# A change to a kernel

A Trainium2 kernel in raw Bass. Each change is traced through the code before it is run; then its result is given, and at the end why.

## The inputs

The reference program's inputs, by name, type and shape:

~~~text
x: float32 [4, 1024, 256]
ctx_1024: float32 [4, 154, 256]
mask_1x1xSxS2_bk0: bool [1, 1, 1024, 154]
L0_xattn_Wq: float32 [256, 256]
L0_xattn_Wk: float32 [256, 256]
L0_xattn_Wv: float32 [256, 256]
L0_xattn_Wo: float32 [256, 256]
L0_xattn_bo: float32 [256]
L0_ffn_weight: float32 [256, 256]
L0_ffn_bias: float32 [256]
~~~

## The kernel

This version passes the check below. Parts that the changes do not touch are left out, as marked.

~~~python
from contextlib import ExitStack
import concourse.bass as bass
from concourse import mybir
ALU = mybir.AluOpType
ACT = mybir.ActivationFunctionType
X = mybir.AxisListType.X
XY = mybir.AxisListType.XY
F32 = mybir.dt.float32
F16 = mybir.dt.float16
BF16 = mybir.dt.bfloat16
F8 = mybir.dt.float8e4
I32 = mybir.dt.int32
U8 = mybir.dt.uint8
RMAX = bass.bass_isa.ReduceOp.max
P = 128
H = 16
DK = 16
NP = H // 2
G = H // 4
T = 4
R = P * T
LW = 32
KR = 97 + H
KM = 97
NEG = -60000.0
EPS = 1e-5
RS = 64.0
SB = 2
MB = 3
ZX = 10
ZX_0 = 10
ZC = 14
LAG = 3
NU = T * NP
EARLY = 26
WITH = (1, 2, 3, 2, 1, 2, 1, 3, 1, 2, 3, 2, 5, 2, 2, 0, 0, 0, 0, 0)
WITH_0 = (0, 0, 2, 2, 2, 2, 2, 3, 2, 2, 3, 2, 5, 3, 2, 0, 0, 0, 0, 0)
MZ = 15
CH = 5
NC = G * CH
def units(with_z, z, part=0, parts=1):
    lo, n = sum(with_z[:z]), with_z[z]
    return range(lo + n * part // parts, lo + n * (part + 1) // parts)
def at(k, per, plus=0):
    return k[0] * (2 * per) + (k[1] * per + plus)
def ahead(k, d):
    n = k[1] + d
    return (k[0] + n // 2, n % 2)
def first(k, d=0):
    return isinstance(k[0], int) and 2 * k[0] + k[1] - d < 0
def xattn_ffn(nc, x, ctx, mask, wq, wk, wv, wo, bo, wf, bf, out):
    B, S, D = x.shape
    SK = ctx.shape[1]
    C = D // P
    L = SK - P
    KP = P + LW
    CT = SK // 2
    NB = B * S // R
    VB = H * LW + G * P
    ST = S // R
# ... lines 61 to 64 left out
    q_dram = nc.dram_tensor("q_dram", (2, 2, D, R), F16, kind="Internal").ap()
    k_dram = nc.dram_tensor("k_dram", (2, D, B * KP), F16, kind="Internal").ap()
    s_dram = nc.dram_tensor("s_dram", (H * R,), F32, kind="Internal").ap()
    r_dram = nc.dram_tensor("r_dram", (2, H * R), F16, kind="Internal").ap()
    with ExitStack() as stack:
        def sb(name, shape, dt):
            return stack.enter_context(nc.sbuf_tensor(name, shape, dt))
        def sem(name):
            return stack.enter_context(nc.semaphore(name))
# ... lines 74 to 110 left out
        m_t = sb("m_t", [H, R], F16)
        p_t = sb("p_t", [P, 2, CH, R], F32)
        o_t = sb("o_t", [P, 2, G, R], F32)
        sums = sb("sums", [P, R * H // P], F32)
# ... lines 115 to 133 left out
        NW = C * D
# ... lines 135 to 146 left out
        ps = stack.enter_context(nc.psum_tensor("ps", [P, 8, 512], F32))
        SC, OB, MX, GP = 0, SB, SB + 1, SB + 1 + MB
# ... lines 149 to 207 left out
        exp_done = sem("exp_done")
        pv_done = sem("pv_done")
        ot_out = sem("ot_out")
# ... lines 211 to 237 left out
        LAST = (B - 1, 1)
        block = stack.enter_context(nc.Block())
        @block.sync
        def _(sp):
            def load_x_a(k):
                if not first(k, 2):
                    sp.wait_ge(xn_ready, at(k, 1, -1))
                sp.sem_inc(past_sp, 1)
                sp.dma_start(x_a[:, k[1]], x_rows[bass.ds(at(k, 1), 1)].rearrange("s p t c -> p (s t) c")
                             ).then_inc(x_a_in[k[1]], 16)
            def send_q(k):
                sp.wait_ge(qhi_out, at(k, C, C))
                sp.wait_ge(qlo_out, at(k, C, C))
                for n, part in enumerate((q_hi, q_lo)):
                    sp.dma_start(q_dram[k[1], n].rearrange("(c p) r -> p c r", p=P), part[:]).then_inc(q_sent, 16)
            def stack_q(k, half):
                sp.wait_ge(q_sent, at(k, 32, 32))
                if not first(k, 2):
                    sp.sem_inc(past_sp, 1)
                    sp.wait_ge(sc_done, at(k, NC, (half - 3) * NC // 2))
                for n, part in enumerate((0, 0, 1)):
                    sp.dma_start(q_st[32 * n:32 * n + 32, k[1], 4 * half:4 * half + 4],
                                 q_dram[k[1], part].rearrange("(p d) r -> d p r", d=32)[:, 4 * half:4 * half + 4]
                                 ).then_inc(q_stacked[k[1]][half], 16)
            def stack_m(k):
                sp.wait_ge(mt_out, at(k, 1, 1))
                sp.dma_start(q_st[KM:KR, k[1]], m_t[:, None, :].to_broadcast([H, NP, R])).then_inc(m_stacked[k[1]], 16)
            def outputs(k, g):
                sp.wait_ge(ot_out, at(k, G, g + 1))
                if g == 0 and not first(k, 2):
                    sp.sem_inc(past_sp, 1)
                    sp.wait_ge(at_ready, at(k, C, -C))
                sp.dma_start(a_raw[64 * (g % 2):64 * (g % 2) + 64, k[1], g // 2], o_t[0:P:2, k[1], g]
                             ).then_inc(a_in[k[1]], 16)
            def gather_sums(k):
                sp.wait_ge(ot_out, at(k, G, G))
                sp.dma_start(s_dram.rearrange("(g i r) -> i g r", i=4, r=R), o_t[1:P:32, k[1]]
                             ).then_inc(sums_sent, 16)
                sp.wait_ge(sums_sent, at(k, 16, 16))
                if not first(k, 1):
                    sp.sem_inc(past_sp, 1)
                    sp.wait_ge(recip, at(k, 1))
                sp.dma_start(sums[:, :], s_dram.rearrange("(p w) -> p w", p=P)).then_inc(sums_in, 16)
            def send_reciprocals(k):
                sp.wait_ge(rs_split, at(k, 2, 2))
                sp.dma_start(r_dram.rearrange("i (p w) -> p i w", p=P), rs_16[:]).then_inc(rs_sent, 16)
                sp.wait_ge(rs_sent, at(k, 16, 16))
                if not first(k, 1):
                    sp.sem_inc(past_sp, 1)
                    sp.wait_ge(rs_spread, at(k, C))
                sp.dma_start(rs_row[:, :], r_dram.rearrange("i (h r) -> (i h) r", r=R)).then_inc(rsrow_in, 16)
            def keys_of(b):
                return k_all[:].rearrange("r p s b k -> r (p s) (b k)")[:, :, bass.ds(b * KP, KP)]
            def half_of(keys, half):
                return keys[:, NP * half:NP * half + NP]
            def k_max_for(b, half):
                sp.dma_start(half_of(k_max[:].rearrange("r p s k -> r (p s) k"), half), half_of(keys_of(b), half)
                             ).then_inc(kmax_in[half], 16)
            def k_now_for(b, half):
                sp.dma_start(half_of(k_now[:].rearrange("r p s k -> r (p s) k"), half), half_of(keys_of(b), half)
                             ).then_inc(know_in[half], 16)
            def v_now_for(b, half):
                W = VB // 4
                sp.dma_start(v_now[:].rearrange("p (m n) -> p m n", m=2)[:, :, W * half:W * half + W],
                             v_all[:].rearrange("p b (m n) -> p (b m) n", m=2)[:, bass.ds(b * 2, 2),
                                                                              W * half:W * half + W]
                             ).then_inc(vnow_in[half], 16)
# ... lines 305 to 365 left out
            def step(k, more=2, back=True):
                j, n, a = ahead(k, -1), ahead(k, 1), ahead(k, 2)
                if more > 1 and not first(k, 2):
                    load_x_a(a)
                if more > 0 and not first(k, 1):
                    stack_q(n, 1)
                if back and k[1] == 0:
                    sp.wait_ge(sc_done, at(k, NC))
                    sp.sem_inc(past_sp, 1)
                    k_now_for(k[0], 1)
                if back:
                    outputs(j, 3)
                    gather_sums(j)
                if back and k[1] == 0:
                    sp.wait_ge(pv_done, at(k, G))
                    sp.sem_inc(past_sp, 1)
                    v_now_for(k[0], 1)
                outputs(k, 0)
                if back:
                    send_reciprocals(j)
                if more > 1 and k[1] == 0:
                    sp.wait_ge(max_done, at(n, NU, NU // 2))
                    sp.sem_inc(past_sp, 1)
                    k_max_for(a[0], 0)
                if more > 0 and k[1] == 1:
                    sp.wait_ge(sc_done, at(k, NC, NC // 2))
                    sp.sem_inc(past_sp, 1)
                    k_now_for(n[0], 0)
                if more > 1:
                    send_q(a)
                outputs(k, 1)
                if more > 0 and k[1] == 1:
                    sp.wait_ge(pv_done, at(k, G, G // 2))
                    sp.sem_inc(past_sp, 1)
                    v_now_for(n[0], 0)
                if more > 0:
                    stack_m(n)
                if more > 1:
                    stack_q(a, 0)
                if more > 1 and k[1] == 0:
                    sp.wait_ge(max_done, at(n, NU, NU))
                    sp.sem_inc(past_sp, 1)
                    k_max_for(a[0], 1)
                outputs(k, 2)
# ... lines 410 to 451 left out
            def load_x_c(k):
                if not first(k, 2):
                    pool.wait_ge(xbo_ready, at(k, 1, -1))
                    pool.sem_inc(past_pool, 1)
                pool.dma_start(x_c[:, k[1]], x_rows[bass.ds(at(k, 1), 1)].rearrange("s p t c -> p (s t) c")
                               ).then_inc(x_c_in[k[1]], 16)
            def residual(k):
                pool.wait_ge(bias_in, 32)
                pool.wait_ge(x_c_in[k[1]], at((k[0], 0), 8, 16))
                if not first(k, 1):
                    pool.wait_ge(x1_ready, at(k, C))
                nc.gpsimd.tensor_tensor(x_bo[:], x_c[:, k[1]], bo_all[:, None, :].to_broadcast([P, T, D]),
                                        ALU.add).then_inc(xbo_ready, 1)
            def ln_c(k):
                pool.wait_ge(lnc_stats, at(k, 1, 1))
                if not first(k, 1):
                    pool.wait_ge(xq_ready, at(k, T))
                nc.gpsimd.tensor_tensor(rs_c[:, 0], ve_c[:, 0], half[:, :], ALU.pow).then_inc(lnc_pool, 1)
                pool.wait_ge(lnc_pool, at(k, 2, 1))
                nc.gpsimd.tensor_tensor(rs_c[:, 1], rs_c[:, 0], ve_c[:, 1], ALU.mult).then_inc(lnc_pool, 1)
            def add_bias(k):
                pool.wait_ge(x1_ready, at(k, C, C))
                if not first(k, 1):
                    pool.wait_ge(y_ready, at(k, 1, 1))
                nc.gpsimd.tensor_tensor(x1_bf[:], x1[:], bf_all[:, None, :].to_broadcast([P, T, D]), ALU.add
                                        ).then_inc(x1bf_ready, 1)
            def finish(k):
                pool.wait_ge(x1bf_ready, at(k, 1, 1))
                pool.wait_ge(ff_out, at(k, C, C))
                nc.gpsimd.tensor_tensor(y[:, k[1]], x1_bf[:], ff[:], ALU.add).then_inc(y_ready, 1)
                pool.wait_ge(y_ready, at(k, 1, 2))
                pool.sem_inc(past_pool, 1)
                pool.dma_start(out_rows[bass.ds(at(k, 1), 1)].rearrange("s p t c -> p (s t) c"), y[:, k[1]]
                               ).then_inc(stored[k[1]], 16)
# ... lines 486 to 506 left out
            def step(k, more=2, back=2):
                if more > 1:
                    ln_a(ahead(k, 2))
                load_x_c(k)
                if back > 1:
                    finish(ahead(k, -2))
                if back > 0:
                    residual(ahead(k, -1))
                    ln_c(ahead(k, -1))
                    add_bias(ahead(k, -1))
                if back > 1:
                    i = ahead(k, -2)
                    pool.wait_ge(stored[i[1]], at((i[0], 0), 8, 16))
# ... lines 520 to 533 left out
        def _(act):
# ... lines 535 to 539 left out
            def evacuate(n, dst, src):
                act.wait_ge(pro_pe, n)
                nc.scalar.activation(dst, src, ACT.Copy).then_inc(pro_act, 1)
            def weight_out(n, i, bank):
                evacuate(n, w_t[:, i].rearrange("p c n -> p (c n)"), ps[:, bank])
# ... lines 545 to 557 left out
            def x_transposed(k):
                for c in range(C):
                    act.wait_ge(xt_done, at(k, C, c + 1))
                    if not first(k, 1) and c == 0:
                        act.wait_ge(q_done, at(k, C))
                    nc.scalar.activation(xn_t[:, c], ps[:, GP + c], ACT.Copy).then_inc(xt_out, 1)
            def q_high(k, c):
                act.wait_ge(q_done, at(k, C, c + 1))
                if not first(k, 1) and c == 0:
                    act.wait_ge(q_sent, at(k, 32))
                nc.scalar.activation(q_hi[:, c], ps[:, GP + c], ACT.Copy).then_inc(qhi_out, 1)
            def max_transposed(k):
                act.wait_ge(mt_done, at(k, 1, 1))
                if not first(k, 1):
                    j = ahead(k, -1)
                    act.wait_ge(m_stacked[j[1]], at((j[0], 0), 8, 16))
                nc.scalar.activation(m_t[:, :], ps[0:H, MX + NU % MB], ACT.Copy).then_inc(mt_out, 1)
            def exps(k, n):
                g = n // CH
                if n % CH == 0 and (not first(k, 1) or g >= 2):
                    act.wait_ge(pv_done, at(k, G, g - 1))
                act.wait_ge(sc_done, at(k, NC, n + 1))
                nc.scalar.activation(p_t[:, g % 2, n % CH], ps[:, SC + n % SB], ACT.Exp, scale=DK ** -0.5
                                     ).then_inc(exp_done, 1)
            def heads_out(k, g):
                act.wait_ge(pv_done, at(k, G, g + 1))
                if g == 0 and not first(k, 2):
                    act.wait_ge(a_in[k[1]], at((k[0], 0), 8 * G))
                    act.wait_ge(sums_sent, at(k, 16, -16))
                nc.scalar.activation(o_t[:, k[1], g], ps[:, OB], ACT.Copy).then_inc(ot_out, 1)
            def quantised_transposed(k):
                for c in range(C):
                    act.wait_ge(xqt_done, at(k, C, c + 1))
                    nc.scalar.activation(xq_t[:, c], ps[:, GP + c], ACT.Copy).then_inc(xqt_out, 1)
            def layer_out(k):
                for u in range(C):
                    act.wait_ge(ff_done, at(k, C, u + 1))
                    if not first(k, 1) and u == 0:
                        act.wait_ge(y_ready, at(k, 1, 1))
                    nc.scalar.activation(ff[:, 2 * u:2 * u + 2].rearrange("p t c -> p (t c)"), ps[:, GP + u],
                                         ACT.Copy).then_inc(ff_out, 1)
            def quantise(k, t):
                if t == 0:
                    act.wait_ge(lnc_pool, at(k, 2, 2))
                    act.sem_inc(past_act, 1)
                nc.scalar.activation(xq[:, t], x1[:, t], ACT.Identity, bias=rs_c[:, 1, t:t + 1],
                                     scale=rs_c[:, 0, t:t + 1], saturate=False).then_inc(xq_ready, 1)
# ... lines 605 to 627 left out
            def step(k, more=2, back=2):
                i, j, n, a = ahead(k, -2), ahead(k, -1), ahead(k, 1), ahead(k, 2)
                zx = ZX if back > 1 else ZX_0
                for z in range(NC):
                    exps(k, z)
                    if z == 2 and back == 1 and first(k, 2):
                        act.wait_ge(wf_done, 1)
                        nc.scalar.activation(wf_t[:].rearrange("p c n -> p (c n)"), wf_ps, ACT.Copy
                                             ).then_inc(wf_out, 1)
                    if z == 1 and back == 0:
                        act.wait_ge(mhalf_stacked, 16)
                        max_transposed(k)
                    if z == 2 and back > 0:
                        heads_out(j, G - 1)
                    if z in (0, 1, 2, 3) and back > 1:
                        quantise(i, z)
                    if z == 5 and more > 0 and back > 1:
                        quantised_transposed(i)
                    if z == 7 and more > 0 and back > 1:
                        layer_out(i)
                    if z % CH == 2 and z > CH and more > 0:
                        heads_out(k, z // CH - 1)
                    if z == zx and more > 1:
                        x_transposed(a)
                    if z in (zx + 2, zx + 3) and more > 1:
                        q_high(a, z - zx - 2)
                    if z == MZ and more > 0:
                        max_transposed(n)
# ... lines 656 to 672 left out
        def _(dve):
            def row_stats(src, stats, done, t):
                nc.vector.bn_stats(stats[:, t], src[:, t]).then_inc(done, 1)
            def row_moments(k, stats, mv, done):
                for t in range(T):
                    dve.wait_ge(done, at(k, 2 * T, t + 1))
                    dve.sem_inc(past_dve, 1)
                    nc.vector.bn_aggr(mv[:, t], stats[:, t]).then_inc(done, 1)
                dve.wait_ge(done, at(k, 2 * T, 2 * T))
            def stats_a(k, t):
                if t == 0:
                    dve.wait_ge(x_a_in[k[1]], at((k[0], 0), 8, 16))
                row_stats(x_a[:, k[1]], st_a, lna_dve, t)
            def moments_a(k):
                row_moments(k, st_a, mv_a, lna_dve)
                if not first(k, 1):
                    dve.wait_ge(lna_pool, at(k, 3))
                nc.vector.tensor_scalar(ve_a[:, 0], mv_a[:, :, 1], EPS, None, ALU.add)
                nc.vector.tensor_scalar(ve_a[:, 1], mv_a[:, :, 0], -1.0, None, ALU.mult
                                        ).then_inc(lna_stats, 1)
            def q_low(k, c):
                dve.wait_ge(qhi_out, at(k, C, c + 1))
                if not first(k, 1) and c == 0:
                    dve.wait_ge(q_sent, at(k, 32))
                nc.vector.tensor_tensor(q_lo[:, c], ps[:, GP + c], q_hi[:, c], ALU.subtract
                                        ).then_inc(qlo_out, 1)
            def maxima(k, u):
                if u == 0 and not first(k, 1):
                    dve.wait_ge(mt_done, at(k, 1))
                p, t = u // T, u % T
                dve.wait_ge(max_done, at(k, NU, u + 1))
                nc.vector.tensor_reduce(m_neg[:, t, 2 * p:2 * p + 2],
                                        ps[:, MX + u % MB, 0:2 * SK].rearrange("p (s k) -> p s k", s=2),
                                        X, ALU.max, negate=True).then_inc(max_red, 1)
            def reciprocals(k):
                dve.wait_ge(sums_in, at(k, 16, 16))
                nc.vector.reciprocal(rsum[:, :], sums[:, :]).then_inc(recip, 1)
                dve.wait_ge(recip, at(k, 1, 1))
                if not first(k, 1):
                    dve.wait_ge(rs_sent, at(k, 16))
                nc.vector.tensor_copy(rs_16[:, 0], rsum[:, :]).then_inc(rs_split, 1)
                dve.wait_ge(rs_split, at(k, 2, 1))
                nc.vector.tensor_tensor(rs_16[:, 1], rsum[:, :], rs_16[:, 0], ALU.subtract).then_inc(rs_split, 1)
            def normalise(k):
                dve.wait_ge(a_in[k[1]], at((k[0], 0), 8 * G, 16 * G))
                if not first(k, 1):
                    dve.wait_ge(wo_done, at(k, C))
                for c in range(C):
                    dve.wait_ge(rs_spread, at(k, C, c + 1))
                    nc.vector.tensor_tensor(a_t[:, c], ps[:, GP + c], a_raw[:, k[1], c], ALU.mult
                                            ).then_inc(at_ready, 1)
            def add_residual(k, u):
                dve.wait_ge(xbo_ready, at(k, 1, 1))
                dve.wait_ge(wo_done, at(k, C, u + 1))
                if u == 0 and not first(k, 1):
                    dve.wait_ge(x1bf_ready, at(k, 1))
                nc.vector.tensor_tensor(x1[:, 2 * u:2 * u + 2].rearrange("p t c -> p (t c)"), ps[:, GP + u],
                                        x_bo[:, 2 * u:2 * u + 2].rearrange("p t c -> p (t c)"), ALU.add
                                        ).then_inc(x1_ready, 1)
            def stats_c(k, t):
                if t % 2 == 0:
                    dve.wait_ge(x1_ready, at(k, C, t // 2 + 1))
                    dve.sem_inc(past_dve, 1)
                row_stats(x1, st_c, lnc_dve, t)
            def moments_c(k):
                row_moments(k, st_c, mv_c, lnc_dve)
                if not first(k, 1):
                    dve.wait_ge(lnc_pool, at(k, 2))
                nc.vector.tensor_scalar(ve_c[:, 0], mv_c[:, :, 1], EPS, None, ALU.add)
                nc.vector.tensor_scalar(ve_c[:, 1], mv_c[:, :, 0], -1.0, None, ALU.mult
                                        ).then_inc(lnc_stats, 1)
# ... lines 744 to 807 left out
            def step(k, more=2, back=2):
                j, n, a = ahead(k, -1), ahead(k, 1), ahead(k, 2)
                zx = ZX if back > 1 else ZX_0
                for z in range(NC):
                    if z == 0 and not back:
                        for u in range(EARLY, NU):
                            maxima(k, u)
                    for u in units(WITH if back > 1 else WITH_0, z) if more > 0 else ():
                        maxima(n, u)
                    zs = zx - 8 if back > 1 else 0
                    if zs <= z < zs + T and more > 1:
                        stats_a(a, z - zs)
                        if z == zs + T - 1:
                            moments_a(a)
                    if z == 8 and back:
                        reciprocals(j)
                    if z in (zx + 2, zx + 3) and more > 1:
                        q_low(a, z - zx - 2)
                    if z == ZC and back and more > 0:
                        normalise(j)
                    if z in (ZC + 1, ZC + 2) and back and more > 0:
                        u = z - ZC - 1
                        add_residual(j, u)
                        for t in (2 * u, 2 * u + 1):
                            stats_c(j, t)
                    if z == ZC + 3 and back and more > 0:
                        moments_c(j)
# ... lines 835 to 840 left out
            def heads_out(g):
                dve.wait_ge(pv_done, G * (NB - 1) + g + 1)
                if g == 0:
                    dve.wait_ge(a_in[1], 16 * G * (B - 1))
                    dve.wait_ge(sums_sent, 16 * (NB - 2))
                nc.vector.tensor_copy(o_t[:, 1, g], ps[:, OB]).then_inc(ot_out, 1)
# ... lines 847 to 870 left out
            dve.wait_ge(lnc_pool, 2 * NB)
            dve.wait_ge(xqt_done, C * (NB - 1))
            for t in range(T // 2, T):
                nc.vector.tensor_scalar(xq[:, t], x1[:, t], rs_c[:, 0, t:t + 1], rs_c[:, 1, t:t + 1], ALU.mult, ALU.add,
                                        saturate=False).then_inc(xq_ready, 1)
            dve.wait_ge(x1bf_ready, NB)
            for u in range(C):
                dve.wait_ge(ff_out, C * (NB - 1) + u + 1)
                nc.vector.tensor_tensor(y[:, 1, 2 * u:2 * u + 2], x1_bf[:, 2 * u:2 * u + 2], ff[:, 2 * u:2 * u + 2],
                                        ALU.add).then_inc(y_last, 1)
        @block.tensor
        def _(pe):
            pe.wait_ge(pool_const, 3)
            def transpose_weight(i, bank):
                pe.wait_ge(w_in[i], 16)
                for c in range(C):
                    for o in range(C):
                        last = nc.tensor.transpose(ps[:, bank, c * D + o * P:c * D + o * P + P],
                                                   w_raw[:, i, o, c * P:c * P + P], ident[:, :])
                last.then_inc(pro_pe, 1)
            pe.wait_ge(ctx_in_s, 16)
            for n in range(4):
                c, s = n // 2, n % 2
                for t in range(4):
                    last = nc.tensor.transpose(ps[:, 1 + n, t * CT:(t + 1) * CT],
                                               ctx_in[:, 4 * s + t, c * P:c * P + P], ident[0:CT, 0:CT])
                last.then_inc(pro_pe, 1)
            transpose_weight(1, 0)
            transpose_weight(0, 5)
            def transpose_x(k):
                pe.wait_ge(xn_ready, at(k, 1, 1))
                if not first(k, 4):
                    pe.wait_ge(ff_out, at(k, C, -3 * C))
                elif not first(k, 3):
                    pe.wait_ge(wf_out, 1)
                elif not first(k, 1):
                    pe.wait_ge(qlo_out, at(k, C))
                for c in range(C):
                    for t in range(T):
                        last = nc.tensor.transpose(ps[:, GP + c, t * P:t * P + P],
                                                   xn[:, t, c * P:c * P + P], ident[:, :])
                    last.then_inc(xt_done, 1)
            def project_q(k, c, parts=(0, 1)):
                if c == 0 and 0 in parts:
                    pe.wait_ge(xt_out, at(k, C, C))
                if c == 0 and first(k, 1):
                    pe.wait_ge(pro_act, 6)
                for i in parts:
                    last = nc.tensor.matmul(ps[:, GP + c], w_t[:, 0, i, c * P:c * P + P], xn_t[:, i],
                                            start=i == 0, stop=i == C - 1)
                if C - 1 in parts:
                    last.then_inc(q_done, 1)
            def transpose_m(k):
                pe.wait_ge(max_red, at(k, T * NP, T * NP))
                for t in range(T):
                    last = nc.tensor.transpose(ps[0:H, MX + NU % MB, t * P:t * P + P], m_neg[:, t], ident[:, :])
                last.then_inc(mt_done, 1)
            def write_out(own):
                def row_scores(k, u):
                    p, t = u // T, u % T
                    if u % (NU // 2) == 0:
                        half = u // (NU // 2)
                        pe.wait_ge(q_stacked[k[1]][half], at((k[0], 0), 24, 48))
                        if first(k, 1):
                            pe.wait_ge(q_ones, 32)
                            pe.wait_ge(ones_sent, 16 * (1 + B))
                            pe.wait_ge(kmax_built, 16 * 7)
                        elif not first(k, 2):
                            pe.wait_ge(kmax_in[half], at((k[0], 0), 8))
                    if not first(k, 1) and u == NU % MB:
                        pe.wait_ge(mt_out, at(k, 1))
                    elif not first(k, 1) and u < MB:
                        pe.wait_ge(max_red, at(k, NU, u - 1))
                    elif u >= MB:
                        pe.wait_ge(max_red, at(k, NU, u - MB + 1))
                    dst = ps[:, MX + u % MB, 0:2 * SK]
                    last = nc.tensor.matmul(dst, q_st[0:KM, k[1], p, t * P:t * P + P],
                                            k_max[0:KM, p, :, 0:SK], start=True, stop=not own)
                    if own:
                        last = nc.tensor.matmul(
                            dst, ident16[:, :],
                            mask_own[:, T * k[1] + t, None, 0:SK].to_broadcast([P, 2, SK]),
                            start=False, stop=True)
                    last.then_inc(max_done, 1)
                def scores(k, n):
                    g, c = n // CH, n % CH
                    if n == 0 and first(k, 1):
                        pe.wait_ge(v_built, 2 + 4)
                    if n == 0 and first(k, 1):
                        pe.wait_ge(mhalf_stacked, 16)
                    if n == (NC // 2 if first(k, 1) else 0):
                        pe.wait_ge(m_stacked[k[1]], at((k[0], 0), 8, 16))
                    if n % (NC // 2) == 0:
                        pe.wait_ge(know_in[n // (NC // 2)], at((k[0], 0), 8, 16))
                    if not first(k, 1) or n >= SB:
                        pe.wait_ge(exp_done, at(k, NC, n - SB + 1))
                    bank = ps[:, SC + n % SB]
                    heads = [(c, 0, P, bank)] if c < 4 else [
                        (j, P, KP, ps[32 * j:32 * j + LW, SC + n % SB]) for j in range(4)]
                    for j, lo, hi, dst in heads:
                        last = nc.tensor.matmul(dst, k_now[:, 2 * g + j // 2, j % 2, lo:hi],
                                                q_st[:, k[1], 2 * g + j // 2], start=True, stop=not own)
                        if own:
                            for t in range(T):
                                last = nc.tensor.matmul(dst[:, t * P:t * P + P],
                                                        mask_own[:, T * k[1] + t, lo:hi], ident16[:, :],
                                                        start=False, stop=t == T - 1)
                    last.then_inc(sc_done, 1)
                def values(k, n):
                    g, c = n // CH, n % CH
                    if c == 0:
                        if not first(k, 1) or g > 0:
                            pe.wait_ge(ot_out, at(k, G, g))
                        if g % 2 == 0:
                            pe.wait_ge(vnow_in[g // 2], at((k[0], 0), 8, 16))
                    pe.wait_ge(exp_done, at(k, NC, n + 1))
                    if c < 4:
                        h = 4 * g + c
                        nc.tensor.matmul(ps[32 * c:32 * c + LW, OB], v_now[:, h * LW:(h + 1) * LW],
                                         p_t[:, g % 2, c], start=True, stop=False)
                    else:
                        nc.tensor.matmul(ps[:, OB], v_now[:, H * LW + g * P:H * LW + (g + 1) * P],
                                         p_t[:, g % 2, c], start=False, stop=True).then_inc(pv_done, 1)
                def spread_reciprocals(k, emptied, count):
                    if first(k, 1):
                        pe.wait_ge(spread_made, 1)
                    pe.wait_ge(rsrow_in, at(k, 16, 16))
                    pe.wait_ge(emptied, count)
                    for c in range(C):
                        nc.tensor.matmul(ps[:, GP + c], spread[:, c], rs_row[:, :], start=True, stop=True
                                         ).then_inc(rs_spread, 1)
                def output(k, u):
                    if u == 0:
                        pe.wait_ge(at_ready, at(k, C, C))
                    for t in (2 * u, 2 * u + 1):
                        for c in range(C):
                            last = nc.tensor.matmul(ps[:, GP + u, (t % 2) * D:(t % 2 + 1) * D],
                                                    a_t[:, c, t * P:t * P + P], w_t[:, 3, c, :],
                                                    start=c == 0, stop=c == C - 1)
                    last.then_inc(wo_done, 1)
                def transpose_xq(k):
                    pe.wait_ge(xq_ready, at(k, T, T))
                    pe.sem_inc(past_pe, 1)
                    for c in range(C):
                        for t in range(T):
                            last = nc.tensor.matmul(ps[:, GP + c, t * P:t * P + P], xq[:, t, c * P:c * P + P],
                                                    ident8[:, :], start=True, stop=True)
                        last.then_inc(xqt_done, 1)
                def layer(k):
                    pe.wait_ge(xqt_out, at(k, C, C))
                    for u in range(C):
                        for t in (2 * u, 2 * u + 1):
                            for c in range(C):
                                last = nc.tensor.matmul(ps[:, GP + u, (t % 2) * D:(t % 2 + 1) * D],
                                                        xq_t[:, c, t * P:t * P + P], wf_t[:, c, :],
                                                        start=c == 0, stop=c == C - 1)
                        last.then_inc(ff_done, 1)
                def step(k, more=2, back=2):
                    i, j, n, a = ahead(k, -2), ahead(k, -1), ahead(k, 1), ahead(k, 2)
                    zx = ZX if back > 1 else ZX_0
                    for z in range(NC):
                        scores(k, z)
                        if z == 0 and back == 0:
                            for u in range(EARLY, NU):
                                row_scores(k, u)
                        if z == 1 and back == 0:
                            transpose_m(k)
                        def search(part):
                            for u in units(WITH if back > 1 else WITH_0, z, part, 3) if more > 0 else ():
                                row_scores(n, u)
                        search(0)
                        if z == 5 and back > 1:
                            transpose_xq(i)
                        if z == 7 and back > 1:
                            layer(i)
                        if z == zx and more > 1:
                            transpose_x(a)
                        if z in (zx + 2, zx + 3) and more > 1:
                            project_q(a, z - zx - 2, (0,))
                        search(1)
                        if z in (zx + 2, zx + 3) and more > 1:
                            project_q(a, z - zx - 2, (1,))
                        search(2)
                        if more > 0 and z == MZ:
                            transpose_m(n)
                        if z == ZC and back > 0 and more > 0:
                            if more > 1:
                                spread_reciprocals(j, qlo_out, at(a, C, C))
                            else:
                                spread_reciprocals(j, ff_out, at(j, C))
                        if z in (ZC + 1, ZC + 2) and back > 0 and more > 0:
                            output(j, z - ZC - 1)
                        if z == 2 and back == 1 and first(k, 2):
                            pe.wait_ge(wf_dve, 7)
                            pe.wait_ge(qlo_out, at(n, C, C))
                            for c in range(C):
                                for o in range(C):
                                    last = nc.tensor.transpose(wf_ps[:, c * D + o * P:c * D + o * P + P],
                                                               wf_q[:, o, c * P:c * P + P], identb[:, :])
                            last.then_inc(wf_done, 1)
                        for v in {LAG % CH: (), (LAG + 1) % CH: (z - LAG - 1, z - LAG)}.get(z % CH, (z - LAG,)):
                            if v >= 0:
                                values(k, v)
                            elif back > 0:
                                values(j, NC + v)
                for c in range(C):
                    project_q((0, 1), c)
                    for u in range(8 * c, 8 * c + 8):
                        row_scores((0, 0), u)
                pe.wait_ge(max_red, NU // 2)
                pe.wait_ge(v_built, 2 + 4)
                for t in range(T):
                    last = nc.tensor.transpose(ps[0:H // 2, SC, t * P:t * P + P], m_neg[:, t, 0:H // 2], ident[:, :])
                last.then_inc(mhalf_done, 1)
                for u in range(8 * C, EARLY):
                    row_scores((0, 0), u)
                step((0, 0), back=0)
                step((0, 1), back=1)
                with pe.Fori(1, B - 1) as h:
                    step((h, 0))
                    step((h, 1))
                step((B - 1, 0), more=1)
                step(LAST, more=0)
                for z in range(NC - LAG, NC):
                    values(LAST, z)
                for k, emptied, count in ((ahead(LAST, -1), ff_out, C * (NB - 2)), (LAST, x1_ready, C * (NB - 1))):
                    spread_reciprocals(k, emptied, count)
                    for u in range(C):
                        output(k, u)
                pe.wait_ge(x1_ready, C * NB)
                for k in (ahead(LAST, -1), LAST):
                    if k == LAST:
                        pe.wait_ge(ff_out, C * (NB - 1))
                    transpose_xq(k)
                    layer(k)
            pe.wait_ge(pro_act, 5)
            for n in range(2 * C):
                c, s = n // 2, n % 2
                for i in range(C):
                    last = nc.tensor.matmul(ps[:, n, 0:2 * SK], w_t[:, 1, i, c * P:c * P + P],
                                            ctx_t[:, i, s * 2 * SK:(s + 1) * 2 * SK], start=i == 0, stop=i == C - 1)
                last.then_inc(kt_done, 1)
            transpose_x((0, 0))
            transpose_weight(2, 4)
            pe.wait_ge(pro_act, 6)
            transpose_weight(3, 5)
            for c in range(C):
                project_q((0, 0), c)
            pe.wait_ge(pro_act, 7)
            pe.wait_ge(klo_out, 3)
            for b in range(B):
                for i in range(C):
                    last = nc.tensor.matmul(ps[:, b // 2, (b % 2) * D:(b % 2 + 1) * D],
                                            ctx_t[:, i, b * SK:b * SK + P], w_t[:, 2, i, :],
                                            start=i == 0, stop=i == C - 1)
            last.then_inc(v_done, 1)
            for b in range(B):
                for j in range(4):
                    for i in range(C):
                        wv_j = w_t[:, 2, i, :].rearrange("p (g j d) -> p g j d", g=G, j=4)[:, :, j]
                        last = nc.tensor.matmul(ps[32 * j:32 * j + L, 2, b * G * DK:(b + 1) * G * DK],
                                                ctx_t[:, i, b * SK + P:(b + 1) * SK], wv_j,
                                                start=i == 0, stop=i == C - 1)
            last.then_inc(v_done, 1)
            transpose_x((0, 1))
            pe.wait_ge(dve_const, 3)
            pe.wait_ge(pro_act, 8)
            pe.wait_ge(klo_out, 4)
            pe.wait_ge(mask_dve, 7)
            differs = nc.tensor.value_load(own_flag[0:1, 0:1])
            with pe.If(differs > 0):
                write_out(True)
            with pe.Else():
                write_out(False)
_OUT = ((4, 1024, 256), "float32")
_INS = ["x", "ctx_1024", "mask_1x1xSxS2_bk0", "L0_xattn_Wq", "L0_xattn_Wk", "L0_xattn_Wv", "L0_xattn_Wo",
        "L0_xattn_bo", "L0_ffn_weight", "L0_ffn_bias"]
def kernel(**inputs):
    import numpy as _np
    import concourse.bacc as _bacc
    from concourse import mybir as _mybir
    from concourse.bass_utils import run_bass_kernel_spmd as _run
    nc = _bacc.Bacc("TRN2", target_bir_lowering=False, num_devices=1)
    arrays, args = {}, []
    for name in _INS:
        a = _np.ascontiguousarray(inputs[name])
        arrays[f"in_{name}_dram"] = a
        args.append(nc.dram_tensor(f"in_{name}_dram", a.shape, _mybir.dt.from_np(a.dtype), kind="ExternalInput").ap())
    dt = _mybir.dt.from_np(_np.dtype(_OUT[1]))
    args.append(nc.dram_tensor("out_dram", _OUT[0], dt, kind="ExternalOutput").ap())
    xattn_ffn(nc, *args)
    r = _run(nc, [arrays], core_ids=[0])
    return r.results[0]["out_dram"]
~~~

## The check

Each version is built for the chip and then run in the instruction-level simulator with its race detector on. The run must end, and the outputs must be finite and agree with the reference within bounds. A version can fail by a data race, a semaphore race, a deadlock, NaN or inf, wrong values, a read of memory that it has not written, or a refusal by the build. The simulator fills memory that was never written with NaN and refuses most reads of bytes that still belong to an earlier tile. The race detector takes semaphore waits and drains, with what follows from them, as order. Queue order serves between TensorE's matmuls and transposes, except in the row-tile case below; on another engine it does not order a compute instruction's write after an earlier compute instruction's read, whatever the distance. It also counts as data races, when nothing orders them, two engines on one PSUM bank and 32-partition quadrant, reads included; two matmuls from different row tiles of one tiling mode into one bank and quadrant; and two Pool instructions in which different Q7 cores both read or both write the same 16 partitions, the cores being counted from each operand's start partition. A wait on an engine's compute instruction covers its earlier compute instructions. Most reads of SBUF or PSUM bytes last written under another tensor's name are refused, padding included.

## Change 1, to the kernel above

~~~diff
--- before.py
+++ after.py
@@ -1068,7 +1068,7 @@
                                     last = nc.tensor.transpose(wf_ps[:, c * D + o * P:c * D + o * P + P],
                                                                wf_q[:, o, c * P:c * P + P], identb[:, :])
                             last.then_inc(wf_done, 1)
-                        for v in {LAG % CH: (), (LAG + 1) % CH: (z - LAG - 1, z - LAG)}.get(z % CH, (z - LAG,)):
+                        for v in ((z - LAG - 2, z - LAG - 1, z - LAG), (z - LAG,), (z - LAG,), (), ())[z % CH]:
                             if v >= 0:
                                 values(k, v)
                             elif back > 0:
~~~

### Trace

1. The diff has one hunk, in the PE `step`. The tuple of value units issued after `scores(k, z)` changes. Touched by it: the order of `values(k, v)`, PSUM bank OB, `p_t`, `v_now`, and the semaphores `exp_done`, `ot_out`, `vnow_in`, `pv_done`. No tensor, shape or constant changes.

2. Constants: G = 4, CH = 5, NC = 20, LAG = 3. The old schedule gave z=4: 0,1; z=5: 2; z=6: 3; z=7: 4; and at the end z=19: 15,16. The units 17, 18, 19 spilled into the next step's z = 0, 1, 2.
   The new schedule gives z=0: -5,-4,-3; z=1: -2; z=2: -1; z=3,4: none; z=5: 0,1,2; z=6: 3; z=7: 4; z=10: 5,6,7; z=15: 10,11,12; z=16: 13; z=17: 14; z=18,19: none. Five units, 15 to 19, now spill over.

3. First trips. In `step((0, 0), back=0)`, z=0 gives negative v and `elif back > 0` skips them. In `step((0, 1), back=1)`, z=0 runs `values(j, 15)`, `16`, `17`, then 18 and 19. Each unit of (0,0) is issued once, in order. The same holds through the loop and for (B-1, 0), whose tail runs in `step(LAST, more=0)`.

4. Can the middle trips deadlock? `values(k, 0)` at z=5 waits for `ot_out` at(k, G, 0), given by ACT `heads_out(j, 3)` at its z=2, which needs `pv_done` from unit 19 of j at PE z=2. That comes earlier. `values(k, 5)` at z=10 needs `heads_out(k, 0)` at ACT z=7, fed by unit 4 at PE z=7. `values(j, 15)` at the next z=0 needs `heads_out(j, 2)` at ACT z=17, fed by unit 14 at PE z=17. `scores(18)` needs only exp 16, issued before that copy. No cycle appears.

5. Is `p_t` overwritten too early? `exps(k, 0)` waits for `pv_done` at(k, G, -1), so group 2 of j is finished and slot 0 is free. `exps(k, 5)` waits for at(k, G, 0), so group 3 of j has left slot 1; unit 19 at z=2 provides it. ACT can meet that wait, as PE needs exp 0 for `scores(2)`, not exp 5. `exps(k, 10)` waits for group 0, issued at PE z=7. These waits cover the later reads.

6. `v_now` half 1 is reloaded by `v_now_for(k[0], 1)` after `pv_done` at(k, G), which is all of j. Half 0 is reloaded after group 1. The later units 15 and 16 of j fall inside the first wait.

7. Last trip: who issues the spill of LAST? After `step(LAST, more=0)` stands `for z in range(NC - LAG, NC): values(LAST, z)`, that is 17, 18, 19. Inside the step, z=15 issues 10,11,12, z=16 issues 13, z=17 issues 14, z=18,19 issue nothing. Units 15 and 16 of LAST are never issued.

8. Consequence for order. Unit 15 has c = 0 and alone carries `pe.wait_ge(ot_out, at(k, G, g))` for g = 3, the wait for group 2 of LAST to be copied out of OB. Unit 17 has c = 2 and waits only for `exp_done` at(k, NC, 18), then writes `ps[64:96, OB]` with `start=True`. With more=0, ACT does not run `heads_out(k, ...)`; DVE's `heads_out(g)` reads `ps[:, OB]` after `pv_done` reaches G*(NB-1)+3. The call sites are left out, but the function is DVE's copy for LAST.

9. Could another wait order that DVE read before unit 17? From unit 14 on, PE waits only for `exp_done` in `scores(18)`, `scores(19)` and unit 17. For those exps ACT waits for `sc_done` and `pv_done`; its printed z > 3 branches with more=0 do nothing else. `spread_reciprocals` stands after the values. Nothing carries the DVE copy of group 2 back to PE. The Trainium skill's PSUM page states that two engines on one bank and quadrant at once collide, so a TensorE write beside a VectorE read needs a semaphore. Here none stands between them.

10. Consequence for values. Heads 12 and 13 of LAST lack their first-part products. On a chip, unit 19 with `start=False` adds on partitions 0-63 to group 2's leftover sums, as their written bits are still set. The result there is finite and wrong. `pv_done` still receives its increment from unit 19, so no hang arises from the missing units.

11. Weighing: steady state closes, and the tail fails. The unordered DVE read against the PE write on OB exists on every schedule, because no wait links them, and is met while running, before outputs are compared. The forecast is a data race on bank OB in the last half-step, with wrong values behind it.

Verdict before the run: it fails with a data race (chance of passing: 2 in 100).

### Result

The version failed with a data race.

~~~text
PsumBankConflict: PSUM bank conflict (core 0): DVE READ(ps) and the earlier PE WRITE(ps) both use PSUM bank 2, partitions 64-95, and nothing orders them: the earlier instruction is PE instruction #1040 and engine DVE is only synchronized with PE instructions through #1034.
Prior Instruction I-6886 :  PE Matmult wait:S[exp_done]>=158 out=[dt.float32@ps_set+263168:[[4096, 32], [1, 512]]] in=[dt.float32@p_t_set+3584:[[5120, 128], [1, 512]], dt.float32@v_now_set+448:[[1024, 128], [1, 32]]] start_tensor_calc=True stop_tensor_calc=False tile_size=(128, 32) tile_position=(0, 64) 
Current Instruction I-2545 : DVE TensorCopy wait:S[pv_done]>=31 out=[dt.float32@o_t_set+3072:[[4096, 128], [1, 512]]] in=[dt.float32@ps_set+1024:[[4096, 128], [1, 512]]]  update:S[ot_out]++1
~~~

## Trying a fix

Steps 7 to 9 found this fault. `exp_done>=158` at `tile_position=(0, 64)` is PE's unit 17 of `LAST`; `pv_done>=31` is DVE's copy of group 2. The tail must issue units 15 to 19: unit 15 waits for `ot_out` 31, and units 15 and 16 supply the missing products.

~~~diff
--- before.py
+++ after.py
@@ -1092,5 +1092,5 @@
                 step((B - 1, 0), more=1)
                 step(LAST, more=0)
-                for z in range(NC - LAG, NC):
+                for z in range(NC - LAG - 2, NC):
                     values(LAST, z)
                 for k, emptied, count in ((ahead(LAST, -1), ff_out, C * (NB - 2)), (LAST, x1_ready, C * (NB - 1))):
~~~

The tail then issues units 15 to 19 once each. Unit 15 waits for `ot_out` 31, which orders the copy of group 2 before every later write to OB, and its `start=True` write opens group 3. Unit 14 stays at z=17, so the copy can still be reached. The remaining risk is a wait in a left-out DVE or ACT line that needs unit 15 inside the step; none of the printed lines does. Chance of passing: 94 in 100.

The patched version passed the check.

The run confirms that the whole check passes with units 15 to 19 in the tail; the patched version was not run on a chip. The patch cures the fault: it restores the wait for the copy of group 2 and both missing products. It keeps the new tuple everywhere. Units 15 to 19 of `LAST` follow `scores(LAST, 19)` in order, as they did before change 1, when z=19 issued 15 and 16 after its scores. The printed code shows no other place to mend.

## Why change 1 failed

The deciding rule is in the check, and the Trainium skill's PSUM page gives its ground: two engines on one bank and quadrant need a semaphore between them. Before the change, z=19 of the last half-step issued units 15 and 16, so the `ot_out` wait stood ahead of unit 17. A chip would be harmed: a possible collision or overwritten group 2, and in any case missing products for heads 12 and 13 (not run).

The trace in hindsight. The forecast was right, by the real cause. Steps 7 to 9 decided it, and they hold: the pair of accesses they name is the pair reported.

Step 8 rested on left-out call sites of DVE's `heads_out`; the reported TensorCopy from bank 2 into `o_t` confirms that the copy runs for LAST. The pass of the patched version settles the steady state of steps 4 to 6 for the check. The wrong values of step 10 were never reached in the failing run, and the patched version, which issues the missing units, agrees with the reference.

To carry over. When a software-pipelined schedule spills more units past the end of a step, count the units its drain loop issues after the last step, and list the waits that only the dropped units carried.
